# A change to a kernel

A Trainium2 kernel in raw Bass. Each change is traced through the code before it is run; then its result is given, and at the end why.

## The inputs

The reference program's inputs, by name, type and shape:

~~~text
x: float32 [16, 56, 256]
ctx_2048: float32 [16, 1500, 256]
L0_attn_w_qkv: float32 [768, 256]
L0_attn_w_out: float32 [256, 256]
L0_attn_w_c1: float32 [64, 256]
L0_attn_w_c2: float32 [1, 64]
L0_xattn_wq: float32 [256, 256]
L0_xattn_bq: float32 [256]
L0_xattn_wkv: float32 [512, 256]
L0_xattn_bkv: float32 [512]
L0_xattn_wp: float32 [256, 256]
L0_xattn_bp: float32 [256]
L0_ffn_gate_w: float32 [256, 8]
L0_ffn_gate_b: float32 [8]
L0_ffn_w1: float32 [8, 256, 1024]
L0_ffn_b1: float32 [8, 1024]
L0_ffn_w2: float32 [8, 1024, 256]
L0_ffn_b2: float32 [8, 256]
~~~

## The kernel

This version passes the check below. Parts that the changes do not touch are left out, as marked.

~~~python
from contextlib import ExitStack
import numpy as np
import concourse.bass as bass
from concourse import mybir
ALU = mybir.AluOpType
ACT = mybir.ActivationFunctionType
AX = mybir.AxisListType
F32 = mybir.dt.float32
F32R = mybir.dt.float32r
BF16 = mybir.dt.bfloat16
F16 = mybir.dt.float16
U32 = mybir.dt.uint32
I32 = mybir.dt.int32
B, S, D = 16, 56, 256
M = 1500
H, DH = 16, 16
E, F = 8, 1024
P = 128
CH = D // P
SP = 64
TILES = B * SP // P
HG = P // DH
PD = 2 * DH
KS = 3 * PD
KA = KS + 2
PAIRS = H // 2
QW = 2 * S
VW = DH + 1
CHUNKS, MC = 3, 500
MT = 125
TPC = MC // MT
UNITS = 4 * CHUNKS
FT = F // P
EARLY_W1, EARLY_W2 = 6, 3
A_STEPS = 15
GT = 2 * B * S // P + E - 1
DUMP = GT * P
EPS = 1e-5
ROUND = 12582912.0
SHIFT = 4096.0
MASKED = -1e30
BANK_S = 0
BANK_T = 3
BANK_O = 5
BANK_KV = 6
XG_BANK, Y_BANK = 0, 1
H_BANK, TH_BANK = 2, 4
BANK_A = 7
def decoder_layer(nc, x_tok, x_T, ctx_T, w_qkv_T, w_out_T, wq, bq_row, w_kv_T, bk_col, bv_row, wp, bp_row,
                  gate_w, gate_b_row, w1, b1, w2, b2, rope_cos, rope_sin, head_mask, pair_mask, causal, ident, iota_row, sel,
                  before, valid, dump, iota_tiles, out):
    with ExitStack() as ctx:
        def sb(name, shape, dt=F32):
            return ctx.enter_context(nc.sbuf_tensor(name, shape, dt))[:]
        def sem(name):
            return ctx.enter_context(nc.semaphore(name))
        ps = ctx.enter_context(nc.psum_tensor("ps", [P, 8, 512], F32))
# ... lines 58 to 73 left out
        o_all = sb("o_all", [P, TILES, D])
# ... lines 75 to 78 left out
        e_tab = sb("e_tab", [P, GT], I32)
# ... lines 80 to 87 left out
        def sb(name, shape, dt=F32):
            return attention.enter_context(nc.sbuf_tensor(name, shape, dt))[:]
# ... lines 90 to 170 left out
        w_rs = sm[:, 2 * CH:3 * CH, 0:2]
        attention.close()
        sb = whole
        w1_sb = sb("w1_sb", [P, E, CH, F])
        w2_sb = sb("w2_sb", [P, E, FT, D])
        hT = sb("hT", [P, FT, P])
        sm8 = sb("sm8", [P, 16, TILES, E])
        e_cmp = sb("e_cmp", [P, GT, E])
        e_sum = sb("e_sum", [P, GT])
        oh16 = sb("oh16", [P, TILES, E], BF16)
        idx8 = sb("idx8", [P, TILES, E], U32)
        st8 = sb("st8", [P, TILES, 6])
        mv8 = sb("mv8", [P, TILES, 2])
        xg = sb("xg", [P, D])
        xgT = sb("xgT", [P, CH, P])
        b1_row = sb("b1_row", [P, F])
        b2_row = sb("b2_row", [P, D])
        hb = sb("hb", [P, F])
        hg = sb("hg", [P, F])
        y_sb = sb("y_sb", [P, D])
        got = w1_sb[:, 0:2].rearrange("p e c f -> p (e c f)").rearrange("p (k t n) -> p k t n", k=2, t=TILES)
        kv_in = sem("kv_in")
        dec_in = sem("dec_in")
        small_in = sem("small_in")
        x_in = sem("x_in")
        ctx_in = [sem(f"ctx_in{k}") for k in range(2)]
        out_done = sem("out_done")
# ... lines 198 to 276 left out
        p_dve = sem("p_dve")
        p_pe = sem("p_pe")
        p_act = sem("p_act")
        w_in = [sem(f"w_in{e}") for e in range(E)]
        w_late = [sem(f"w_late{e}") for e in range(E)]
        w_ready = sem("w_ready")
        zeroed = sem("zeroed")
        scattered = sem("scattered")
        xg_in = sem("xg_in")
        b1_in = sem("b1_in")
        b2_in = sem("b2_in")
        y_out = sem("y_out")
        tx_done = sem("tx_done")
        xgT_done = sem("xgT_done")
        m1_done = sem("m1_done")
        hb_done = sem("hb_done")
        gelu_done = sem("gelu_done")
        th_done = sem("th_done")
        hT_act = sem("hT_act")
        hT_dve = sem("hT_dve")
        m2_done = sem("m2_done")
        y_ready = sem("y_ready")
        gathered = [sem(f"gathered{t}") for t in range(TILES)]
# ... lines 300 to 303 left out
        f_out = sem("f_out")
        k_dram = nc.dram_tensor("k_dram", (CH, P, 2, MC), F16).ap()
        xs = nc.dram_tensor("xs", (DUMP + 2 * TILES * P, D), F32).ap()
        ys = nc.dram_tensor("ys", (GT * P, D), F32).ap()
        xs_tiles = xs[0:DUMP].rearrange("(g p) n -> g p n", p=P)
        ys_tiles = ys.rearrange("(g p) n -> g p n", p=P)
        FOR_KV = [(wkv_raw, w_kv_T), (bk_sb[:], bk_col), (bv_b[:], bv_row)]
        FOR_DEC = [(wqkv_sb[:], w_qkv_T), (cos_sb[:], rope_cos), (sin_sb[:], rope_sin), (id32[:], ident),
                   (hmask[:], head_mask), (pmask[:], pair_mask), (causal_sb[:], causal), (wout_sb[:], w_out_T)]
        SMALL = [(w_nat[0], wq), (w_nat[1], wp), (bq_b[:], bq_row), (bp_b[:], bp_row), (gw_sb[:], gate_w),
                 (gb_b[:], gate_b_row), (sel_sb[:], sel), (before32, before), (valid_sb[:], valid),
                 (dump_sb[:], dump), (iota_t[:], iota_tiles), (iota8[:], iota_row)]
        ORDER = ((0, 2, 1, 3), (0, 1, 2, 3), (0, 2, 1, 3))
        def unit_slots(slot):
            edges = [0, 2, 3, 5, 6, 8, 9, 11, UNITS]
            us = list(range(edges[slot - 1], edges[slot]))
            return us[:1], us[1:]
        B_SLOTS = {3: 0, 5: 1, 6: 2, 9: 3, 10: 4, 11: 5}
        A_AT = {s: s - 1 if s < 6 else s - 2 for s in range(1, 2 + A_STEPS) if s != 6}
        A_AT_ACT = {s: k for s, k in A_AT.items() if k not in (4, 9)} | {6: 4, 12: 9}
        block = ctx.enter_context(nc.Block())
        at = {}
        @block.vector
        def _(dve):
            V = nc.vector
            def quantise(src, am, s, rs, t1, dst, own, n, rows):
# ... lines 330 to 335 left out
                dve.wait_ge(own, n + 3)
                V.tensor_tensor(t1, src, rs.unsqueeze(2).to_broadcast(shape), ALU.mult).then_inc(own, 1)
                dve.wait_ge(own, n + 4)
                V.tensor_scalar(t1, t1, ROUND, ROUND - 127.0, ALU.add, ALU.max).then_inc(own, 1)
                dve.wait_ge(own, n + 5)
                V.tensor_scalar(dst, t1, ROUND + 127.0, ROUND, ALU.min, ALU.subtract).then_inc(own, 1)
# ... lines 342 to 345 left out
            def weights_to_int8(n):
                quantise(w_nat[n], w_am[:, :, n], w_s[:, :, n], w_rs[:, :, n], w_t[n], w_int[n], set_dve, 2 + 8 * n, CH)
                for c in range(CH):
                    V.tensor_scalar(w_diag[n][:, c], id32[:], w_s[:, c, n:n + 1], None, ALU.mult).then_inc(set_dve, 1)
            def ctx_hi_step(b, j, c, first=False):
                k = (CHUNKS * j + c) % 2
                dve.wait_ge(ctx_in[k], 8 * (CHUNKS * b + c - k) + 16)
                if not first:
                    dve.wait_ge(unit_done, 4 * (CHUNKS * b + c - 1))
                V.tensor_copy(ctx_hi[:, k], ctx_raw[:, k]).then_inc(ctx_hi_done, 1)
            def unit_step(b, par, u):
                c, g = u // 4, ORDER[u // 4][u % 4]
                if g < 2:
                    dve.wait_ge(unit_done, UNITS * b + u + 1)
                    dve.wait_ge(k_hi_done, 2 * (CHUNKS * b + c) + g + 1)
                    V.scalar_tensor_tensor(k_two[:, g, 1], ps[:, BANK_KV, 0:MC], bk_sb[:, g:g + 1], k_two[:, g, 0],
                                           ALU.add, ALU.subtract).then_inc(unit_out, 1)
            def max_step(b, p):
                n = PAIRS * b + p + 1
                dve.wait_ge(s_done, n)
                V.tensor_reduce(negmax[0:QW], ps[0:QW, BANK_S:BANK_S + CHUNKS, 0:MC], AX.XY, ALU.max,
                                negate=True).then_inc(max_done, 1)
                dve.wait_ge(max_done, n)
                V.tensor_scalar(nm_row[0:QW, KS:KS + 1], negmax[0:QW], 1.0 / SHIFT, None, ALU.mult).then_inc(nm_hi_done, 1)
                dve.wait_ge(nm_hi_done, n)
                V.scalar_tensor_tensor(nm_row[0:QW, KS + 1:KA], negmax[0:QW], 1.0 / SHIFT, nm_row[0:QW, KS:KS + 1],
                                       ALU.mult, ALU.subtract).then_inc(nm_lo_done, 1)
# ... lines 373 to 461 left out
            def kbd_part(j):
                dve.wait_ge(a_qkT_done, 1)
                for g in range(CH):
                    V.tensor_tensor(a_kbd[:, j, g], a_qkT[:, CH + g, SP * j:SP * j + SP].unsqueeze(1).to_broadcast([P, HG, SP]),
                                    hmask[:].unsqueeze(2).to_broadcast([P, HG, SP]), ALU.mult).then_inc(a_kbd_done, 1)
            def b_step(k, t):
                if k == 2:
                    dve.wait_ge(b_p_done, t + 1)
                    V.scalar_tensor_tensor(b_y, ps[:, BANK_A, 0:D], b_s[:], swp_b[:], ALU.mult, ALU.mult).then_inc(b_sum, 1)
                elif k == 5:
                    dve.wait_ge(b_gate_done, t + 1)
                    V.tensor_tensor(lg_all[:, bass.ds(t, 1)].rearrange("p a e -> p (a e)"), ps[:, BANK_A, 0:E], gb_b[:],
                                    ALU.add).then_inc(b_lg_done, 1)
                    dve.wait_ge(b_x2_kept, t + 1)
# ... lines 476 to 505 left out
            def unit_steps(b, j, us, ctx_on):
                for u in us:
                    unit_step(b, j, u)
                    if u % 4 == 3:
                        c = u // 4
                        if c == 0:
                            ctx_hi_step(b, j, 2)
                        elif ctx_on:
                            ctx_hi_step(b + 1, 1 - j, c - 1)
# ... lines 515 to 571 left out
            def own(ins):
                ins.then_inc(p_dve, 1)
                n[0] += 1
            def settle():
                dve.wait_ge(p_dve, n[0])
# ... lines 577 to 644 left out
            own(V.tensor_tensor(slot_scatter[:], slot_f, dump_sb[:], ALU.add))
            at["slots"] = n[0]
            own(V.tensor_copy(slot_gather[:], slot_f))
            def bias_step(g, first=False):
                for i in range(2):
                    dve.wait_ge(m1_done, 2 * g + i + 1)
                    if i == 0:
                        dve.wait_ge(b1_in, 16 * (g + 1))
                        if not first:
                            dve.wait_ge(gelu_done, g)
                    V.tensor_tensor(hb[:, 512 * i:512 * i + 512], ps[:, H_BANK + i], b1_row[:, 512 * i:512 * i + 512],
                                    ALU.add).then_inc(hb_done, 1)
            def around(g, left=GT, first=False):
                dve.wait_ge(th_done, 2 * g + 2)
                V.tensor_copy(hT[:, 4:8], ps[:, TH_BANK + 1].rearrange("p (f n) -> p f n", f=4)).then_inc(hT_dve, 1)
                if left > 1:
                    bias_step(g + 1)
                dve.wait_ge(m2_done, g + 1)
                dve.wait_ge(b2_in, 16 * (g + 1))
                if not first:
                    dve.wait_ge(y_out, 16 * g)
                V.tensor_tensor(y_sb[:], ps[:, Y_BANK, 0:D], b2_row[:], ALU.add).then_inc(y_ready, 1)
            bias_step(0, True)
            around(0, first=True)
            with dve.Fori(1, GT - 3) as g:
                around(g)
            for left in (3, 2, 1):
                around(GT - left, left)
            def normalise(t):
                dve.wait_ge(f_rstd, t + 1)
                V.tensor_scalar(o_all[:, t], acc[:, t], mv8[:, t, 0:1], sm[:, 5, t:t + 1],
                                ALU.subtract, ALU.mult).then_inc(f_out, 1)
            for t in range(TILES):
                dve.wait_ge(gathered[t], 32)
                for k in range(2):
                    V.scalar_tensor_tensor(acc[:, t], got[:, k, t], comb[:, k, t:t + 1], acc[:, t], ALU.mult, ALU.add).then_inc(f_sum, 1)
                    dve.wait_ge(f_sum, 2 * t + k + 1)
                V.bn_stats(st8[:, t], acc[:, t]).then_inc(f_stat, 1)
                dve.wait_ge(f_stat, 2 * t + 1)
                V.bn_aggr(mv8[:, t], st8[:, t]).then_inc(f_stat, 1)
                dve.wait_ge(f_stat, 2 * t + 2)
                V.tensor_scalar(sm[:, 4, t:t + 1], mv8[:, t, 1:2], EPS, None, ALU.add).then_inc(f_var, 1)
                if t >= 3:
                    normalise(t - 3)
# ... lines 689 to 691 left out
        def _(sp):
            for dst, src in FOR_KV:
                sp.dma_start(dst, src[:]).then_inc(kv_in, 16)
            def load_x(t, first=False):
                if not first:
                    sp.wait_ge(a_y_done, t)
                sp.dma_start(a_x[:], x_tok[bass.ds(t, 1)].rearrange("a p n -> (a p) n")).then_inc(x_in, 16)
                sp.dma_start(a_xT[:], x_T[bass.ds(t, 1)].rearrange("a p c n -> (a p) c n")).then_inc(x_in, 16)
            def load_ctx(b, j, c, first=False):
                if not first:
                    sp.wait_ge(ctx_lo_done, CHUNKS * b + c - 1)
                sp.dma_start(ctx_raw[:, (CHUNKS * j + c) % 2], ctx_T[bass.ds(b, 1), c].rearrange("a p c n -> (a p) c n")).then_inc(ctx_in[(CHUNKS * j + c) % 2], 16)
            def k_chunk(b, par, c, ctx_next):
                for g in range(CH):
                    sp.wait_ge(unit_out, UNITS * b + 4 * c + ORDER[c].index(g) + 1)
                    sp.dma_start(k_dram[g], k_two[:, g]).then_inc(k_out[g], 16)
                    sp.wait_ge(k_out[g], 16 * (CHUNKS * b + c + 1))
                    for i, part in enumerate((0, 1, 0)):
                        sp.dma_start(k_st[PD * i:PD * i + PD, par, 4 * g:4 * g + 4, MC * c:MC * c + MC],
                                     k_dram[g, :, part].rearrange("(r d) n -> d r n", r=4)).then_inc(k_in[g], 16)
                    if g == 0 and ctx_next is not None:
                        load_ctx(ctx_next[0], ctx_next[1], c)
# ... lines 714 to 722 left out
            sp.dma_start(k_st[KS:KA].rearrange("p a r n -> p (a r) n")[:, 1:, 0:M],
                         k_st[KS:KA, 0, 0:1, 0:M].to_broadcast([KA - KS, 2 * PAIRS - 1, M])).then_inc(ones_in, 16)
            k_chunk(0, 0, 0, (1, 1))
            sp.wait_ge(set_pool, 5)
            sp.dma_start(xs_tiles.rearrange("g p n -> p g n"), zeros[:].unsqueeze(1).to_broadcast([P, GT, D])).then_inc(zeroed, 16)
            k_chunk(0, 0, 1, (1, 1))
            k_chunk(0, 0, 2, (1, 1))
# ... lines 730 to 734 left out
            for c in range(CHUNKS):
                k_chunk(B - 1, 1, c, None)
            sp.wait_ge(o_done, B)
            for e in range(EARLY_W1):
                sp.dma_start(w1_sb[:, e], w1[e]).then_inc(w_in[e], 16)
            sp.wait_ge(b_lg_done, TILES)
            sp.wait_ge(b_x2_kept, TILES)
            for e in range(EARLY_W2):
                sp.dma_start(w2_sb[:, e], w2[e]).then_inc(w_in[e], 16)
            def load_xg(g):
                sp.dma_start(xg[:], xs_tiles[bass.ds(g, 1)].rearrange("a p n -> (a p) n")).then_inc(xg_in, 16)
            def load_b1(g):
                e = sp.value_load(e_tab[0:1, bass.ds(g, 1)], min_val=0, max_val=E - 1)
                sp.dma_start(b1_row[:], b1[bass.ds(e, 1)].to_broadcast([P, F])).then_inc(b1_in, 16)
            def load_b2(g):
                e = sp.value_load(e_tab[0:1, bass.ds(g, 1)], min_val=0, max_val=E - 1)
                sp.dma_start(b2_row[:], b2[bass.ds(e, 1)].to_broadcast([P, D])).then_inc(b2_in, 16)
            sp.wait_ge(p_dve, at["tiles known"])
            load_b1(0)
            load_b2(0)
            sp.wait_ge(scattered, 16 * 2 * TILES)
            load_xg(0)
            sp.wait_ge(tx_done, 1)
            load_xg(1)
            sp.wait_ge(hb_done, 2)
            load_b1(1)
            sp.wait_ge(tx_done, 2)
            load_xg(2)
            def around(g, left=GT):
                if left > 2:
                    sp.wait_ge(hb_done, 2 * g + 4)
                    load_b1(g + 2)
                if left > 3:
                    sp.wait_ge(tx_done, g + 3)
                    load_xg(g + 3)
                sp.wait_ge(y_ready, g + 1)
                sp.dma_start(ys_tiles[bass.ds(g, 1)].rearrange("a p n -> (a p) n"), y_sb[:]).then_inc(y_out, 16)
                if left > 1:
                    load_b2(g + 1)
            with sp.Fori(0, GT - 3) as g:
                around(g)
            for left in (3, 2, 1):
                around(GT - left, left)
            for t in range(TILES):
                sp.wait_ge(f_out, t + 1)
                for j in range(2):
                    sp.dma_start(out[2 * t + j], o_all[SP * j:SP * j + S, t]).then_inc(out_done, 16)
            sp.wait_ge(out_done, 16 * B)
        @block.gpsimd
        def _(pool):
            nc.gpsimd.memset(ones[:], 1.0).then_inc(set_pool, 1)
            nc.gpsimd.memset(neg_half[:], -0.5).then_inc(set_pool, 1)
            nc.gpsimd.memset(a_vb[:], 0.0).then_inc(set_pool, 1)
            nc.gpsimd.memset(ones16[:], 1.0).then_inc(set_pool, 1)
            nc.gpsimd.memset(zeros[:], 0.0).then_inc(set_pool, 1)
            nc.gpsimd.memset(scan_t[:, :, 0:4], 0.0).then_inc(set_pool, 1)
            nc.gpsimd.memset(scan_e[:, :, 0:4], 0.0).then_inc(set_pool, 1)
            nc.gpsimd.memset(o_all[:], 0.0).then_inc(set_pool, 1)
            nc.gpsimd.memset(nm_row[:], 0.0).then_inc(set_pool, 1)
            nc.gpsimd.memset(k_st[:, :, :, M:M + 4], 0.0).then_inc(set_pool, 1)
            pool.wait_ge(set_pool, 10)
            nc.gpsimd.memset(k_st[KS:KA, 0, 0, 0:M], SHIFT).then_inc(set_pool, 1)
            pool.wait_ge(set_pool, 11)
            nc.gpsimd.memset(v_sb[:, 0, :, :, DH:VW], 1.0).then_inc(set_pool, 1)
            def ctx_lo_step(b, j, c, first=False):
                if not first:
                    pool.wait_ge(unit_done, 4 * (CHUNKS * b + c - 1))
                k = (CHUNKS * j + c) % 2
                pool.wait_ge(ctx_hi_done, CHUNKS * b + c + 1)
                nc.gpsimd.tensor_tensor(ctx_lo[:, k], ctx_raw[:, k], ctx_hi[:, k].bitcast(F32),
                                        ALU.subtract).then_inc(ctx_lo_done, 1)
            def kbd_step(t, batches=(0, 1)):
                pool.wait_ge(a_qkT_done, t + 1)
                for g in range(CH):
                    for j in batches:
                        nc.gpsimd.tensor_tensor(
                            a_kbd[:, j, g],
                            a_qkT[:, CH + g, SP * j:SP * j + SP].unsqueeze(1).to_broadcast([P, HG, SP]),
                            hmask[:].unsqueeze(2).to_broadcast([P, HG, SP]), ALU.mult).then_inc(a_kbd_done, 1)
            def rstd_step(t):
                pool.wait_ge(a_ln, 3 * t + 3)
                nc.gpsimd.tensor_tensor(a_rstd[:], a_ve[:], neg_half[:, 0:1], ALU.pow).then_inc(a_rstd_done, 1)
            def b_rstd_step(t):
                pool.wait_ge(b_ln, 3 * t + 3)
                nc.gpsimd.tensor_tensor(b_rstd[:], b_ve[:], neg_half[:, 0:1], ALU.pow).then_inc(b_rstd_done, 1)
            def qbd_step(t, j, h, first=False):
                if j == 0:
                    pool.wait_ge(a_qlo_done, 2 * t + h + 1)
                if not first and h == 0:
                    pool.wait_ge(st_done, CHUNKS * PAIRS * (2 * t + j - 1))
                nc.gpsimd.tensor_tensor(
                    qbd[0:KS, j, 4 * h:4 * h + 4],
                    q_st[:, 4 * h:4 * h + 4, SP * j:SP * j + S].unsqueeze(2).to_broadcast([KS, 4, 2, S]),
                    pmask[:].unsqueeze(1).unsqueeze(3).to_broadcast([KS, 4, 2, S]), ALU.mult).then_inc(qbd_done, 1)
            ctx_lo_step(0, 0, 1, True)
            pool.wait_ge(dec_in, 16 * len(FOR_DEC))
            nc.gpsimd.tensor_copy(id16[:], id32[:]).then_inc(set_pool, 1)
            nc.gpsimd.tensor_copy(id_f16[:], id32[:, 0:QW]).then_inc(set_pool, 1)
            kbd_step(0, (1,))
            pool.wait_ge(small_in, 16 * len(SMALL))
            nc.gpsimd.tensor_copy(before16[:], before32).then_inc(set_pool, 1)
            ctx_lo_step(0, 0, 2)
            ctx_lo_step(1, 1, 0)
            rstd_step(0)
            pool.wait_ge(set_pe, 5)
            nc.gpsimd.memset(v_sb[:, 1, :, :, DH:VW], 1.0).then_inc(ones_v, 1)
            for j in range(2):
                for h in range(2):
                    qbd_step(0, j, h, True)
            def iteration(it, t_before):
                ctx_lo_step(2 * it + 1, 1, 1)
                kbd_step(it + 1)
# ... lines 847 to 863 left out
            b_rstd_step(TILES - 1)
            pool.wait_ge(zeroed, 16)
            pool.wait_ge(p_dve, at["slots"])
            for t in range(TILES):
                for k in range(2):
                    nc.gpsimd.indirect_dma_start(
                        out=xs, out_offset=bass.IndirectOffsetOnAxis(ap=slot_scatter[:, t, k:k + 1], axis=0),
                        in_=acc[:, t], in_offset=None).then_inc(scattered, 16)
            for e in range(E):
                ahead = e + 1
                if EARLY_W2 <= ahead < E:
                    if ahead >= EARLY_W1:
                        nc.gpsimd.dma_start(w1_sb[:, ahead], w1[ahead]).then_inc(w_late[ahead], 16)
                    nc.gpsimd.dma_start(w2_sb[:, ahead], w2[ahead]).then_inc(w_late[ahead], 16)
                early = (e < EARLY_W1) + (e < EARLY_W2)
                if early:
                    pool.wait_ge(w_in[e], 16 * early)
                if early < 2:
                    pool.wait_ge(w_late[e], 16 * (2 - early))
                nc.gpsimd.memset(w_mark[:, e:e + 1], 0.0).then_inc(w_ready, 1)
            pool.wait_ge(y_out, 16 * GT)
            def last_rstd(t):
                pool.wait_ge(f_var, t + 1)
                nc.gpsimd.tensor_tensor(sm[:, 5, t:t + 1], sm[:, 4, t:t + 1], neg_half[:, 0:1], ALU.pow).then_inc(f_rstd, 1)
            for t in range(TILES):
                for k in range(2):
                    nc.gpsimd.indirect_dma_start(
                        out=got[:, k, t], out_offset=None, in_=ys,
                        in_offset=bass.IndirectOffsetOnAxis(ap=slot_gather[:, t, k:k + 1], axis=0)).then_inc(gathered[t], 16)
                if t >= 3:
                    last_rstd(t - 3)
# ... lines 895 to 897 left out
        def _(act):
            def copy(dst, src):
                return nc.scalar.copy(dst, src)
            def weights_step(n):
                act.wait_ge(set_pe, 2 * n + 2)
                copy((wqqT, wpqT)[n][:], ps[:, BANK_S + n].bitcast(BF16)[:, 0:CH * D].rearrange("p (c n) -> p c n", c=CH)).then_inc(set_act, 1)
                act.wait_ge(set_pe, 2 * n + 3)
                copy((swq_b, swp_b)[n][:], ps[:, BANK_T + n, 0:D]).then_inc(set_act, 1)
            def k_hi_step(b, u):
                c, g = u // 4, ORDER[u // 4][u % 4]
                if not (isinstance(b, int) and b == 0 and c == 0):
                    act.wait_ge(k_in[g], 48 * (CHUNKS * b + c))
                act.wait_ge(unit_done, UNITS * b + u + 1)
                nc.scalar.activation(k_two[:, g, 0], ps[:, BANK_KV, 0:MC], ACT.Identity,
                                     bias=bk_sb[:, g:g + 1]).then_inc(k_hi_done, 1)
            def v_step(b, par, u):
                c, g = u // 4, ORDER[u // 4][u % 4]
                m = TPC * c + 2 * (g - 2)
                act.wait_ge(unit_done, UNITS * b + u + 1)
                copy(v_sb[0:MT, par, m:m + 2, :, 0:DH],
                     ps[0:MT, BANK_KV].rearrange("p (t h d) -> p t h d", t=2, h=H)).then_inc(unit_out, 1)
            def units(b_next, par, us):
                for u in us:
                    if ORDER[u // 4][u % 4] < 2:
                        k_hi_step(b_next, u)
                    else:
                        v_step(b_next, par, u)
            def row_step(b, par, p):
                act.wait_ge(row_done, PAIRS * b + p + 1)
                copy(qbd[KS:KA, par, p], ps[KS:KA, BANK_T:BANK_T + 2, TPC * QW:TPC * QW + S]).then_inc(row_out, 1)
            def exp_step(b, p, g):
                n = CHUNKS * p + g
                act.wait_ge(st_done, CHUNKS * PAIRS * b + n + 1)
                nc.scalar.activation(pT[0:MT, p % 2, TPC * g:TPC * g + TPC],
                                     ps[0:MT, BANK_T + n % 2, 0:TPC * QW].rearrange("p (t n) -> p t n", t=TPC),
                                     ACT.Exp).then_inc(exp_done, 1)
            def oT_step(b, half):
                act.wait_ge(pv_done, PAIRS * b + 4 * half + 4)
                copy(oT_sb[:, 4 * half:4 * half + 4], ps[:, BANK_O, 0:4 * QW].rearrange("p (c n) -> p c n", c=4)).then_inc(oT_done, 1)
# ... lines 937 to 965 left out
            def b_step(k, t):
                if k == 1:
                    act.wait_ge(b_toq_done, t + 1)
                    copy(b_oqT, ps[:, BANK_A].bitcast(BF16)[:, 0:D].rearrange("p (c n) -> p c n", c=CH)).then_inc(b_oqT_done, 1)
                elif k == 4:
                    act.wait_ge(b_tx2_done, t + 1)
                    copy(b_x2T, ps[:, BANK_A, 0:D].rearrange("p (c n) -> p c n", c=CH)).then_inc(b_x2T_done, 1)
                    copy(acc[:, bass.ds(t, 1)].rearrange("p a n -> p (a n)"), b_x2).then_inc(b_x2_kept, 1)
            def batch(b, j, t_next, units_on, t_before):
                for slot in range(1, PAIRS + 1):
# ... lines 976 to 990 left out
                    units(b + 1, 1 - j, late)
            act.wait_ge(kv_in, 16 * len(FOR_KV))
            for k in range(A_STEPS):
                if k < UNITS:
# ... lines 995 to 1006 left out
            for k in range(6):
                b_step(k, TILES - 1)
            act.wait_ge(p_dve, at["gaps"])
            nc.scalar.activation(sm[:, 8], sm[:, 7], ACT.Exp).then_inc(p_act, 1)
            def xgT_step(g):
                act.wait_ge(tx_done, g + 1)
                copy(xgT[:], ps[:, XG_BANK, 0:D].rearrange("p (c n) -> p c n", c=CH)).then_inc(xgT_done, 1)
            def gelu_step(g):
                act.wait_ge(hb_done, 2 * g + 2)
                nc.scalar.activation(hg[:], hb[:], ACT.Gelu_apprx_tanh).then_inc(gelu_done, 1)
            def around(g, left=GT):
                act.wait_ge(th_done, 2 * g + 1)
                copy(hT[:, 0:4], ps[:, TH_BANK].rearrange("p (f n) -> p f n", f=4)).then_inc(hT_act, 1)
                if left > 1:
                    gelu_step(g + 1)
                if left > 2:
                    xgT_step(g + 2)
            xgT_step(0)
            gelu_step(0)
            xgT_step(1)
            with act.Fori(0, GT - 3) as g:
                around(g)
            for left in (3, 2, 1):
                around(GT - left, left)
        @block.tensor
        def _(pe):
            mm = nc.tensor.matmul
            def transpose(dst, src, n):
                return nc.tensor.transpose(dst, src, (id16 if src.dtype == BF16 else id32)[0:n, 0:n])
            def weights_step(n):
# ... lines 1037 to 1043 left out
                pe.wait_ge(set_dve, 2 + 8 * n + 8)
                mm(ps[:, BANK_T + n, 0:D], ones[:], w_diag[n].rearrange("p c n -> p (c n)"), start=True, stop=True).then_inc(set_pe, 1)
            SPLIT = ((0, 0), (0, 1), (1, 0))
            def unit(b, j, u, first=False):
                c, g = u // 4, ORDER[u // 4][u % 4]
                place = (CHUNKS * j + c) % 2
# ... lines 1050 to 1065 left out
                last.then_inc(unit_done, 1)
            def scores(b, j, p, first=False):
                if p % 4 == 0:
                    pe.wait_ge(k_in[p // 4], 48 * CHUNKS * (b + 1))
# ... lines 1070 to 1076 left out
            def shift_row(b, p):
                pe.wait_ge(nm_lo_done, PAIRS * b + p + 1)
                if not (isinstance(b, int) and b == 0 and p == 0):
                    pe.wait_ge(exp_done, CHUNKS * (PAIRS * b + p))
                for hp in range(2):
                    last = mm(ps[0:KA, BANK_T + hp, TPC * QW:TPC * QW + S], nm_row[0:QW], id_f16[0:QW, S * hp:S * hp + S],
                              start=True, stop=True)
                last.then_inc(row_done, 1)
# ... lines 1085 to 1114 left out
            def o_back(b, j):
                pe.wait_ge(oT_done, 2 * b + 2)
                for h in range(H):
                    last = mm(ps[SP * j:SP * j + S, BANK_O, VW * h:VW * h + VW], oT_sb[:, h // 2, S * (h % 2):S * (h % 2) + S],
                              sel_sb[:, 0:VW], start=True, stop=True)
                last.then_inc(o_back_done, 1)
            def a_step(k, t, first=False):
                A = ps[:, BANK_A]
# ... lines 1123 to 1191 left out
            def b_step(k, t, beside=False):
                A = ps[:, BANK_A]
                if k == 1:
                    if beside:
                        pe.wait_ge(a_masked, 2 * t + 6)
                    pe.wait_ge(b_oq_done, t + 1)
                    for c in range(CH):
                        last = transpose(A.bitcast(BF16)[:, P * c:P * c + P], b_oq[:, P * c:P * c + P], P)
                    last.then_inc(b_toq_done, 1)
                elif k == 2:
                    if beside:
                        pe.wait_ge(a_masked, 2 * t + 6)
                    pe.wait_ge(b_oqT_done, t + 1)
                    for c in range(CH):
                        last = mm(A[:, 0:D], b_oqT[:, c], wpqT[:, c], start=(c == 0), stop=(c == CH - 1))
                    last.then_inc(b_p_done, 1)
                elif k == 4:
                    if beside:
                        pe.wait_ge(a_oT_done, t + 3)
                    pe.wait_ge(b_x2_done, t + 1)
                    for c in range(CH):
                        last = transpose(A[:, P * c:P * c + P], b_x2[:, P * c:P * c + P], P)
                    last.then_inc(b_tx2_done, 1)
                elif k == 5:
                    if beside:
                        pe.wait_ge(a_y_done, t + 3)
                    pe.wait_ge(b_x2T_done, t + 1)
                    for c in range(CH):
                        last = mm(A[:, 0:E], b_x2T[:, c], gw_sb[:, c], start=(c == 0), stop=(c == CH - 1))
                    last.then_inc(b_gate_done, 1)
            def b_over(k, t):
                if k in (1, 2, 4, 5):
                    pe.wait_ge({1: b_oqT_done, 2: b_sum, 4: b_x2T_done, 5: b_lg_done}[k], 3 * t + 1 if k == 2 else t + 1)
# ... lines 1225 to 1276 left out
            o_back(B - 1, 1)
            for k in range(6):
                b_step(k, TILES - 1)
            pe.wait_ge(p_dve, at["choices"])
            choices = oh16[:].rearrange("p t e -> p (t e)")
            mm(ps[:, 5, 0:TILES * E], before16[:], choices, start=True, stop=True).then_inc(p_pe, 1)
            mm(ps[:, 6, 0:TILES * E], ones16[:], choices, start=True, stop=True).then_inc(p_pe, 1)
            def expert_of(g):
                e = pe.value_load(e_tab[0:1, bass.ds(g, 1)], min_val=0, max_val=E - 1)
                pe.wait_ge(w_ready, e + 1)
                return e
            def tx(g):
                pe.wait_ge(xg_in, 16 * (g + 1))
                for c in range(CH):
                    last = transpose(ps[:, XG_BANK, P * c:P * c + P], xg[:, P * c:P * c + P], P)
                last.then_inc(tx_done, 1)
            def m1(g, e, i, first=False):
                if i == 0:
                    pe.wait_ge(xgT_done, g + 1)
                if not first:
                    pe.wait_ge(hb_done, 2 * g - 1 + i)
                for c in range(CH):
                    last = mm(ps[:, H_BANK + i], xgT[:, c],
                              w1_sb[:, bass.ds(e, 1), c, 512 * i:512 * i + 512].rearrange("p a n -> p (a n)"),
                              start=(c == 0), stop=(c == CH - 1))
                last.then_inc(m1_done, 1)
            def th(g):
                pe.wait_ge(gelu_done, g + 1)
                for f in range(FT):
                    last = transpose(ps[:, TH_BANK + f // 4, P * (f % 4):P * (f % 4) + P], hg[:, P * f:P * f + P], P)
                    if f % 4 == 3:
                        last.then_inc(th_done, 1)
            def m2(g, e, first=False):
                pe.wait_ge(hT_act, g + 1)
                pe.wait_ge(hT_dve, g + 1)
                if not first:
                    pe.wait_ge(y_ready, g)
                for f in range(FT):
                    last = mm(ps[:, Y_BANK, 0:D], hT[:, f],
                              w2_sb[:, bass.ds(e, 1), f].rearrange("p a n -> p (a n)"), start=(f == 0), stop=(f == FT - 1))
                last.then_inc(m2_done, 1)
            def around(g, left=GT, first=False):
                if left > 1:
                    e_next = expert_of(g + 1)
                    m1(g + 1, e_next, 0)
                th(g)
                if left > 1:
                    m1(g + 1, e_next, 1)
                if left > 2:
                    tx(g + 2)
                m2(g, expert_of(g), first)
            pe.wait_ge(p_dve, at["tiles known"])
            tx(0)
            e0 = expert_of(0)
            m1(0, e0, 0, True)
            m1(0, e0, 1, True)
            tx(1)
            around(0, first=True)
            with pe.Fori(1, GT - 3) as g:
                around(g)
            for left in (3, 2, 1):
                around(GT - left, left)
def dump_rows():
    row, tile, choice = np.ogrid[0:P, 0:TILES, 0:2]
    return np.where(row % SP < S, 0, DUMP + (choice * TILES + tile) * P + row).astype(np.float32)
def tables():
# ... lines 1343 to 1351 left out
    return {"rope_cos": cos, "rope_sin": np.ascontiguousarray(sin_pair), "head_mask": head, "pair_mask": pair, "causal": causal,
            "ident": np.eye(P, dtype=np.float32), "sel": np.tile(np.eye(32, dtype=np.float32), (P // 32, 1)),
# ... lines 1354 to 1357 left out
def kernel(x, ctx_2048, L0_attn_w_qkv, L0_attn_w_out, L0_attn_w_c1, L0_attn_w_c2, L0_xattn_wq, L0_xattn_bq,
# ... lines 1359 to 1362 left out
    def halves(a):
        return a.reshape(-1, P, a.shape[-1]).transpose(1, 0, 2)
    def rows(v):
        return np.broadcast_to(v.reshape(1, -1), (P, v.size))
# ... lines 1367 to 1385 left out
    args = {k: nc.dram_tensor(k, v.shape, mybir.dt.from_np(v.dtype), kind="ExternalInput").ap() for k, v in arrays.items()}
    out = nc.dram_tensor("out", (B, S, D), F32, kind="ExternalOutput").ap()
# ... lines 1388 to 1391 left out
~~~

## The check

Each version is built for the chip and then run in the instruction-level simulator with its race detector on. The run must end, and the outputs must be finite and agree with the reference within bounds. A version can fail by a data race, a semaphore race, a deadlock, NaN or inf, wrong values, a read of memory that it has not written, or a refusal by the build. The simulator fills memory that was never written with NaN and refuses most reads of bytes that still belong to an earlier tile.

## Change 1, to the kernel above

~~~diff
--- before.py
+++ after.py
@@ -31,7 +31,7 @@
 TPC = MC // MT
 UNITS = 4 * CHUNKS
 FT = F // P
-EARLY_W1, EARLY_W2 = 6, 3
+EARLY_W2 = 3
 A_STEPS = 15
 GT = 2 * B * S // P + E - 1
 DUMP = GT * P
@@ -43,8 +43,8 @@
 BANK_T = 3
 BANK_O = 5
 BANK_KV = 6
-XG_BANK, Y_BANK = 0, 1
-H_BANK, TH_BANK = 2, 4
+XG_BANK, B1_BANK = 0, 7
+H_BANK, Y_BANK = 1, 5
 BANK_A = 7
 def decoder_layer(nc, x_tok, x_T, ctx_T, w_qkv_T, w_out_T, wq, bq_row, w_kv_T, bk_col, bv_row, wp, bp_row,
                   gate_w, gate_b_row, w1, b1, w2, b2, rope_cos, rope_sin, head_mask, pair_mask, causal, ident, iota_row, sel,
@@ -171,9 +171,9 @@
         w_rs = sm[:, 2 * CH:3 * CH, 0:2]
         attention.close()
         sb = whole
-        w1_sb = sb("w1_sb", [P, E, CH, F])
+        w1_sb = sb("w1_sb", [P, 2, CH, F])
         w2_sb = sb("w2_sb", [P, E, FT, D])
-        hT = sb("hT", [P, FT, P])
+        hT = sb("hT", [P, 2, FT, P])
         sm8 = sb("sm8", [P, 16, TILES, E])
         e_cmp = sb("e_cmp", [P, GT, E])
         e_sum = sb("e_sum", [P, GT])
@@ -181,14 +181,14 @@
         idx8 = sb("idx8", [P, TILES, E], U32)
         st8 = sb("st8", [P, TILES, 6])
         mv8 = sb("mv8", [P, TILES, 2])
-        xg = sb("xg", [P, D])
-        xgT = sb("xgT", [P, CH, P])
-        b1_row = sb("b1_row", [P, F])
-        b2_row = sb("b2_row", [P, D])
-        hb = sb("hb", [P, F])
-        hg = sb("hg", [P, F])
-        y_sb = sb("y_sb", [P, D])
-        got = w1_sb[:, 0:2].rearrange("p e c f -> p (e c f)").rearrange("p (k t n) -> p k t n", k=2, t=TILES)
+        xg = sb("xg", [P, 2, D])
+        xgT = sb("xgT", [P, 2, CH, P])
+        b1_nat = sb("b1_nat", [E * FT, P])
+        b1_col = sb("b1_col", [P, E, FT])
+        b2_all = sb("b2_all", [P, E, D])
+        y_sb = sb("y_sb", [P, 2, D])
+        warm = sb("warm", [P, 1])
+        got = w1_sb.rearrange("p e c f -> p (e c f)").rearrange("p (k t n) -> p k t n", k=2, t=TILES)
         kv_in = sem("kv_in")
         dec_in = sem("dec_in")
         small_in = sem("small_in")
@@ -278,7 +278,7 @@
         p_pe = sem("p_pe")
         p_act = sem("p_act")
         w_in = [sem(f"w_in{e}") for e in range(E)]
-        w_late = [sem(f"w_late{e}") for e in range(E)]
+        w1_in = sem("w1_in")
         w_ready = sem("w_ready")
         zeroed = sem("zeroed")
         scattered = sem("scattered")
@@ -289,11 +289,9 @@
         tx_done = sem("tx_done")
         xgT_done = sem("xgT_done")
         m1_done = sem("m1_done")
-        hb_done = sem("hb_done")
+        b1_T = sem("b1_T")
+        b1_out = sem("b1_out")
         gelu_done = sem("gelu_done")
-        th_done = sem("th_done")
-        hT_act = sem("hT_act")
-        hT_dve = sem("hT_dve")
         m2_done = sem("m2_done")
         y_ready = sem("y_ready")
         gathered = [sem(f"gathered{t}") for t in range(TILES)]
@@ -645,31 +643,30 @@
             own(V.tensor_tensor(slot_scatter[:], slot_f, dump_sb[:], ALU.add))
             at["slots"] = n[0]
             own(V.tensor_copy(slot_gather[:], slot_f))
-            def bias_step(g, first=False):
-                for i in range(2):
-                    dve.wait_ge(m1_done, 2 * g + i + 1)
-                    if i == 0:
-                        dve.wait_ge(b1_in, 16 * (g + 1))
-                        if not first:
-                            dve.wait_ge(gelu_done, g)
-                    V.tensor_tensor(hb[:, 512 * i:512 * i + 512], ps[:, H_BANK + i], b1_row[:, 512 * i:512 * i + 512],
-                                    ALU.add).then_inc(hb_done, 1)
-            def around(g, left=GT, first=False):
-                dve.wait_ge(th_done, 2 * g + 2)
-                V.tensor_copy(hT[:, 4:8], ps[:, TH_BANK + 1].rearrange("p (f n) -> p f n", f=4)).then_inc(hT_dve, 1)
-                if left > 1:
-                    bias_step(g + 1)
+            def xgT_step(g, par):
+                dve.wait_ge(tx_done, g + 1)
+                V.tensor_copy(xgT[:, par], ps[:, XG_BANK, 0:D].rearrange("p (c n) -> p c n", c=CH)).then_inc(xgT_done, 1)
+            def y_step(g, par, first=False):
+                e = dve.value_load(e_tab[0:1, bass.ds(g, 1)], min_val=0, max_val=E - 1)
                 dve.wait_ge(m2_done, g + 1)
-                dve.wait_ge(b2_in, 16 * (g + 1))
                 if not first:
-                    dve.wait_ge(y_out, 16 * g)
-                V.tensor_tensor(y_sb[:], ps[:, Y_BANK, 0:D], b2_row[:], ALU.add).then_inc(y_ready, 1)
-            bias_step(0, True)
-            around(0, first=True)
-            with dve.Fori(1, GT - 3) as g:
-                around(g)
-            for left in (3, 2, 1):
-                around(GT - left, left)
+                    dve.wait_ge(y_out, 16 * (g - 1))
+                V.tensor_tensor(y_sb[:, par], ps[:, Y_BANK + par, 0:D], b2_all[:, bass.ds(e, 1)].rearrange("p a n -> p (a n)"),
+                                ALU.add).then_inc(y_ready, 1)
+            xgT_step(0, 0)
+            xgT_step(1, 1)
+            dve.wait_ge(b2_in, 16)
+            xgT_step(2, 0)
+            y_step(0, 0, True)
+            xgT_step(3, 1)
+            y_step(1, 1, True)
+            with dve.Fori(0, (GT - 5) // 2) as it:
+                for par in range(2):
+                    xgT_step(2 * it + 4 + par, par)
+                    y_step(2 * it + 2 + par, par)
+            xgT_step(GT - 1, 0)
+            for g in range(GT - 3, GT):
+                y_step(g, g % 2)
             def normalise(t):
                 dve.wait_ge(f_rstd, t + 1)
                 V.tensor_scalar(o_all[:, t], acc[:, t], mv8[:, t, 0:1], sm[:, 5, t:t + 1],
@@ -735,51 +732,39 @@
             for c in range(CHUNKS):
                 k_chunk(B - 1, 1, c, None)
             sp.wait_ge(o_done, B)
-            for e in range(EARLY_W1):
-                sp.dma_start(w1_sb[:, e], w1[e]).then_inc(w_in[e], 16)
             sp.wait_ge(b_lg_done, TILES)
             sp.wait_ge(b_x2_kept, TILES)
+            sp.dma_start(b1_nat[:], b1.rearrange("e (f p) -> (e f) p", p=P)).then_inc(b1_in, 16)
             for e in range(EARLY_W2):
                 sp.dma_start(w2_sb[:, e], w2[e]).then_inc(w_in[e], 16)
-            def load_xg(g):
-                sp.dma_start(xg[:], xs_tiles[bass.ds(g, 1)].rearrange("a p n -> (a p) n")).then_inc(xg_in, 16)
-            def load_b1(g):
+            sp.dma_start(b2_all[:], b2.unsqueeze(0).to_broadcast([P, E, D])).then_inc(b2_in, 16)
+            def load_w1(g, par):
                 e = sp.value_load(e_tab[0:1, bass.ds(g, 1)], min_val=0, max_val=E - 1)
-                sp.dma_start(b1_row[:], b1[bass.ds(e, 1)].to_broadcast([P, F])).then_inc(b1_in, 16)
-            def load_b2(g):
-                e = sp.value_load(e_tab[0:1, bass.ds(g, 1)], min_val=0, max_val=E - 1)
-                sp.dma_start(b2_row[:], b2[bass.ds(e, 1)].to_broadcast([P, D])).then_inc(b2_in, 16)
+                sp.dma_start(w1_sb[:, par], w1[bass.ds(e, 1)].rearrange("a p c n -> (a p) c n")).then_inc(w1_in, 16)
             sp.wait_ge(p_dve, at["tiles known"])
-            load_b1(0)
-            load_b2(0)
+            load_w1(0, 0)
+            load_w1(1, 1)
+            def load_xg(g, par):
+                sp.dma_start(xg[:, par], xs_tiles[bass.ds(g, 1)].rearrange("a p n -> (a p) n")).then_inc(xg_in, 16)
+            def store_y(g, par):
+                sp.wait_ge(y_ready, g + 1)
+                sp.dma_start(ys_tiles[bass.ds(g, 1)].rearrange("a p n -> (a p) n"), y_sb[:, par]).then_inc(y_out, 16)
             sp.wait_ge(scattered, 16 * 2 * TILES)
-            load_xg(0)
+            load_xg(0, 0)
+            load_xg(1, 1)
             sp.wait_ge(tx_done, 1)
-            load_xg(1)
-            sp.wait_ge(hb_done, 2)
-            load_b1(1)
-            sp.wait_ge(tx_done, 2)
-            load_xg(2)
-            def around(g, left=GT):
-                if left > 2:
-                    sp.wait_ge(hb_done, 2 * g + 4)
-                    load_b1(g + 2)
-                if left > 3:
-                    sp.wait_ge(tx_done, g + 3)
-                    load_xg(g + 3)
-                sp.wait_ge(y_ready, g + 1)
-                sp.dma_start(ys_tiles[bass.ds(g, 1)].rearrange("a p n -> (a p) n"), y_sb[:]).then_inc(y_out, 16)
-                if left > 1:
-                    load_b2(g + 1)
-            with sp.Fori(0, GT - 3) as g:
-                around(g)
-            for left in (3, 2, 1):
-                around(GT - left, left)
-            for t in range(TILES):
-                sp.wait_ge(f_out, t + 1)
-                for j in range(2):
-                    sp.dma_start(out[2 * t + j], o_all[SP * j:SP * j + S, t]).then_inc(out_done, 16)
-            sp.wait_ge(out_done, 16 * B)
+            load_xg(2, 0)
+            with sp.Fori(0, (GT - 3) // 2) as it:
+                for par in range(2):
+                    sp.wait_ge(m1_done, 4 * it + 2 + 2 * par)
+                    load_w1(2 * it + 2 + par, par)
+                    sp.wait_ge(tx_done, 2 * it + 2 + par)
+                    load_xg(2 * it + 3 + par, 1 - par)
+                    store_y(2 * it + par, par)
+            sp.wait_ge(m1_done, 2 * GT - 4)
+            load_w1(GT - 1, 0)
+            for g in range(GT - 3, GT):
+                store_y(g, g % 2)
         @block.gpsimd
         def _(pool):
             nc.gpsimd.memset(ones[:], 1.0).then_inc(set_pool, 1)
@@ -869,17 +854,10 @@
                     nc.gpsimd.indirect_dma_start(
                         out=xs, out_offset=bass.IndirectOffsetOnAxis(ap=slot_scatter[:, t, k:k + 1], axis=0),
                         in_=acc[:, t], in_offset=None).then_inc(scattered, 16)
+            for e in range(EARLY_W2, E):
+                nc.gpsimd.dma_start(w2_sb[:, e], w2[e]).then_inc(w_in[e], 16)
             for e in range(E):
-                ahead = e + 1
-                if EARLY_W2 <= ahead < E:
-                    if ahead >= EARLY_W1:
-                        nc.gpsimd.dma_start(w1_sb[:, ahead], w1[ahead]).then_inc(w_late[ahead], 16)
-                    nc.gpsimd.dma_start(w2_sb[:, ahead], w2[ahead]).then_inc(w_late[ahead], 16)
-                early = (e < EARLY_W1) + (e < EARLY_W2)
-                if early:
-                    pool.wait_ge(w_in[e], 16 * early)
-                if early < 2:
-                    pool.wait_ge(w_late[e], 16 * (2 - early))
+                pool.wait_ge(w_in[e], 16)
                 nc.gpsimd.memset(w_mark[:, e:e + 1], 0.0).then_inc(w_ready, 1)
             pool.wait_ge(y_out, 16 * GT)
             def last_rstd(t):
@@ -1008,26 +986,28 @@
                 b_step(k, TILES - 1)
             act.wait_ge(p_dve, at["gaps"])
             nc.scalar.activation(sm[:, 8], sm[:, 7], ACT.Exp).then_inc(p_act, 1)
-            def xgT_step(g):
-                act.wait_ge(tx_done, g + 1)
-                copy(xgT[:], ps[:, XG_BANK, 0:D].rearrange("p (c n) -> p c n", c=CH)).then_inc(xgT_done, 1)
-            def gelu_step(g):
-                act.wait_ge(hb_done, 2 * g + 2)
-                nc.scalar.activation(hg[:], hb[:], ACT.Gelu_apprx_tanh).then_inc(gelu_done, 1)
-            def around(g, left=GT):
-                act.wait_ge(th_done, 2 * g + 1)
-                copy(hT[:, 0:4], ps[:, TH_BANK].rearrange("p (f n) -> p f n", f=4)).then_inc(hT_act, 1)
-                if left > 1:
-                    gelu_step(g + 1)
-                if left > 2:
-                    xgT_step(g + 2)
-            xgT_step(0)
-            gelu_step(0)
-            xgT_step(1)
-            with act.Fori(0, GT - 3) as g:
-                around(g)
-            for left in (3, 2, 1):
-                around(GT - left, left)
+            act.wait_ge(b1_T, 1)
+            copy(b1_col[:].rearrange("p e f -> p (e f)"), ps[:, B1_BANK, 0:E * FT]).then_inc(b1_out, 1)
+            act.wait_ge(b1_out, 1)
+            nc.scalar.activation(warm[:], b1_col[:, 0, 0:1], ACT.Gelu_apprx_tanh)
+            def gelu_step(g, par, first=False):
+                e = act.value_load(e_tab[0:1, bass.ds(g, 1)], min_val=0, max_val=E - 1)
+                if not first:
+                    act.wait_ge(m2_done, g - 1)
+                for i in range(2):
+                    act.wait_ge(m1_done, 2 * g + i + 1)
+                    for q in range(4):
+                        last = nc.scalar.activation(hT[:, par, 4 * i + q], ps[:, H_BANK + 2 * par + i, P * q:P * q + P],
+                                                    ACT.Gelu_apprx_tanh,
+                                                    bias=b1_col[:, bass.ds(e, 1), 4 * i + q:4 * i + q + 1].rearrange("p a n -> p (a n)"))
+                    last.then_inc(gelu_done, 1)
+            act.wait_ge(p_dve, at["tiles known"])
+            gelu_step(0, 0, True)
+            gelu_step(1, 1, True)
+            with act.Fori(0, (GT - 3) // 2) as it:
+                for par in range(2):
+                    gelu_step(2 * it + 2 + par, par)
+            gelu_step(GT - 1, 0)
         @block.tensor
         def _(pe):
             mm = nc.tensor.matmul
@@ -1277,6 +1257,8 @@
             o_back(B - 1, 1)
             for k in range(6):
                 b_step(k, TILES - 1)
+            pe.wait_ge(b1_in, 16)
+            transpose(ps[:, B1_BANK, 0:E * FT], b1_nat[:], E * FT).then_inc(b1_T, 1)
             pe.wait_ge(p_dve, at["choices"])
             choices = oh16[:].rearrange("p t e -> p (t e)")
             mm(ps[:, 5, 0:TILES * E], before16[:], choices, start=True, stop=True).then_inc(p_pe, 1)
@@ -1285,57 +1267,56 @@
                 e = pe.value_load(e_tab[0:1, bass.ds(g, 1)], min_val=0, max_val=E - 1)
                 pe.wait_ge(w_ready, e + 1)
                 return e
-            def tx(g):
+            def tx(g, par):
                 pe.wait_ge(xg_in, 16 * (g + 1))
+                pe.wait_ge(xgT_done, g)
                 for c in range(CH):
-                    last = transpose(ps[:, XG_BANK, P * c:P * c + P], xg[:, P * c:P * c + P], P)
+                    last = transpose(ps[:, XG_BANK, P * c:P * c + P], xg[:, par, P * c:P * c + P], P)
                 last.then_inc(tx_done, 1)
-            def m1(g, e, i, first=False):
-                if i == 0:
-                    pe.wait_ge(xgT_done, g + 1)
+            def m1(g, par, first=False):
+                pe.wait_ge(w1_in, 16 * (g + 1))
+                pe.wait_ge(xgT_done, g + 1)
+                for i in range(2):
+                    if not first:
+                        pe.wait_ge(gelu_done, 2 * g - 3 + i)
+                    for q in range(4):
+                        f = 4 * i + q
+                        for c in range(CH):
+                            last = mm(ps[:, H_BANK + 2 * par + i, P * q:P * q + P],
+                                      w1_sb[:, par, c, P * f:P * f + P], xgT[:, par, c],
+                                      start=(c == 0), stop=(c == CH - 1))
+                    last.then_inc(m1_done, 1)
+            def m2(g, par, first=False):
+                e = expert_of(g)
                 if not first:
-                    pe.wait_ge(hb_done, 2 * g - 1 + i)
-                for c in range(CH):
-                    last = mm(ps[:, H_BANK + i], xgT[:, c],
-                              w1_sb[:, bass.ds(e, 1), c, 512 * i:512 * i + 512].rearrange("p a n -> p (a n)"),
-                              start=(c == 0), stop=(c == CH - 1))
-                last.then_inc(m1_done, 1)
-            def th(g):
-                pe.wait_ge(gelu_done, g + 1)
+                    pe.wait_ge(y_ready, g - 1)
                 for f in range(FT):
-                    last = transpose(ps[:, TH_BANK + f // 4, P * (f % 4):P * (f % 4) + P], hg[:, P * f:P * f + P], P)
-                    if f % 4 == 3:
-                        last.then_inc(th_done, 1)
-            def m2(g, e, first=False):
-                pe.wait_ge(hT_act, g + 1)
-                pe.wait_ge(hT_dve, g + 1)
-                if not first:
-                    pe.wait_ge(y_ready, g)
-                for f in range(FT):
-                    last = mm(ps[:, Y_BANK, 0:D], hT[:, f],
+                    if f % 4 == 0:
+                        pe.wait_ge(gelu_done, 2 * g + f // 4 + 1)
+                    last = mm(ps[:, Y_BANK + par, 0:D], hT[:, par, f],
                               w2_sb[:, bass.ds(e, 1), f].rearrange("p a n -> p (a n)"), start=(f == 0), stop=(f == FT - 1))
                 last.then_inc(m2_done, 1)
-            def around(g, left=GT, first=False):
-                if left > 1:
-                    e_next = expert_of(g + 1)
-                    m1(g + 1, e_next, 0)
-                th(g)
-                if left > 1:
-                    m1(g + 1, e_next, 1)
-                if left > 2:
-                    tx(g + 2)
-                m2(g, expert_of(g), first)
             pe.wait_ge(p_dve, at["tiles known"])
-            tx(0)
-            e0 = expert_of(0)
-            m1(0, e0, 0, True)
-            m1(0, e0, 1, True)
-            tx(1)
-            around(0, first=True)
-            with pe.Fori(1, GT - 3) as g:
-                around(g)
-            for left in (3, 2, 1):
-                around(GT - left, left)
+            tx(0, 0)
+            m1(0, 0, True)
+            tx(1, 1)
+            m1(1, 1, True)
+            tx(2, 0)
+            m2(0, 0, True)
+            m1(2, 0)
+            tx(3, 1)
+            m2(1, 1, True)
+            with pe.Fori(0, (GT - 5) // 2) as it:
+                for par in range(2):
+                    m1(2 * it + 3 + par, 1 - par)
+                    tx(2 * it + 4 + par, par)
+                    m2(2 * it + 2 + par, par)
+            m1(GT - 2, 1)
+            tx(GT - 1, 0)
+            m2(GT - 3, 0)
+            m1(GT - 1, 0)
+            m2(GT - 2, 1)
+            m2(GT - 1, 0)
 def dump_rows():
     row, tile, choice = np.ogrid[0:P, 0:TILES, 0:2]
     return np.where(row % SP < S, 0, DUMP + (choice * TILES + tile) * P + row).astype(np.float32)
~~~

### Trace

**Step 1. Hunks in order.**
- Constants: `EARLY_W1` goes. `B1_BANK` = 7, `H_BANK` = 1, `Y_BANK` = 5, and `TH_BANK` goes.
- Buffers: `w1_sb` shrinks from 8 experts to 2 slots. `hT`, `xg`, `xgT` and `y_sb` get 2 slots. `b1_nat`, `b1_col`, `b2_all` and `warm` are new. `b1_row`, `b2_row`, `hb` and `hg` go. `got` covers all of `w1_sb`.
- Semaphores: `w1_in`, `b1_T` and `b1_out` are new. `w_late`, `hb_done`, `th_done`, `hT_act` and `hT_dve` go.
- Vector: `xgT_step`, and `y_step` with banks 5 and 6.
- Sync: `w1` is streamed per tile, `xg` is double-buffered, `y` stores alternate slots, and the block's tail is replaced.
- GpSimd: late `w2` loads count on `w_in[e]`.
- Scalar: `b1` is copied out of PSUM, and Gelu runs from PSUM into `hT`.
- Tensor: one `b1` transpose, `m1` gives a transposed result, and there is a new schedule.

**Step 2. Trip counts.** `GT` = 2·16·56/128 + 7 = 21. The Sync loop makes 9 trips: `load_w1` 2..19, `load_xg` 3..20, `store_y` 0..17. The tail adds `load_w1(20, 0)` and stores 18..20. The Tensor loop makes 8 trips: `m1` 3..18, `tx` 4..19, `m2` 2..17, and its tail gives `m1` 19 and 20, `tx` 20, `m2` 18..20. Vector covers `xgT` 0..20 and `y` 0..20. Scalar covers `gelu` 0..20. Each index occurs once, and slot parity agrees with `g % 2`.

**Step 3. Is there a cycle of waits?** In the first trip Sync waits `m1_done` ≥ 2 and issues `w1` tile 2, waits `tx_done` ≥ 2 and issues `xg` tile 3, then waits `y_ready` ≥ 1. `m1(2)` needs `w1_in` 48 and `gelu_done` 1 and 2, all supplied earlier. `y_step(0)` follows `xgT_step(2)`, and Tensor runs `tx(2)` before `m2(0)`. In a middle trip, it = 4, par = 0, `m1_done` ≥ 18 means `m1(8)` is done, and slot 0 is refilled for tile 10. At the end `m1_done` ≥ 38 means `m1(18)` is done, then tile 20 goes to slot 0. No cycle is seen.

**Step 4. Slot reuse.** `gelu_step(g)` waits `m2_done` ≥ g − 1, so `m2(g-2)` has finished reading `hT[par]`. `m1` waits `gelu_done` ≥ 2g − 3 + i, the Gelu of tile g − 2 on that bank. `xgT_step(g)` waits `tx_done` ≥ g + 1, and `tx(g)` stands after `m1(g-1)` in Tensor's program. The Trainium skill's TensorE page says matmuls start and complete in program order, so `xgT[par]` is free. `tx(g)` waits `xgT_done` ≥ g for bank 0. `m2` waits `y_ready` ≥ g − 1 for its bank.

**Step 5. Banks and operands.** `H_BANK + 2 * par + i` gives banks 1, 2 and 3, 4. `XG_BANK` is 0, and Y takes 5 and 6. Bank 7 takes the `b1` transpose after the last gate matmul. Can it meet Vector's logits read of bank 7? Sync loads `b1_nat` only after `sp.wait_ge(b_lg_done, TILES)`, and Tensor waits `b1_in`. That is ordered.

Banks 5 and 6 also hold the routing matmuls. `m2(0)` passes through `w_ready`, which GpSimd raises after `at["slots"]`.

Several `start=True` groups in one bank run one after another on disjoint columns, and each is finished before the next clears the bits. The transpose takes [64, 128] to [128, 64] with a 64-wide identity. The Gelu bias is a [P, 1] SBUF operand. The mathematics of `m1` is w1ᵀ·x per 128 rows, which matches `b1_col` laid out as (e f).

**Step 6. Who writes the new buffers before they are read?** `b1_col` is written by the copy after `b1_T`, and `act.wait_ge(b1_out, 1)` precedes `warm`. `b2_all` is covered by `dve.wait_ge(b2_in, 16)`. `e_tab` reads on Scalar follow `at["tiles known"]`; on Vector they follow `tx_done`, which Tensor raises after that same wait. Placement over the closed attention buffers rests on left-out declarations and is not judged. Allocation shrinks by about 48 KiB in `w1_sb` and grows much less elsewhere.

**Step 7. Can each DMA wait be met only by its own DMA?** The printed code before the change keeps one group in flight per semaphore. `load_xg(1)` came after `tx_done` ≥ 1, and `y_step` waited `y_out` ≥ 16·g, all earlier stores. The context loads use two semaphores, `ctx_in[k]`.

Now Sync issues `load_w1(0, 0)` and `load_w1(1, 1)` with no wait between, both `.then_inc(w1_in, 16)`. Tensor waits `pe.wait_ge(w1_in, 16 * (g + 1))`, so `m1(0)` starts at 16. The Trainium skill's DMA page says a DMA's 16 increments come from engines that finish independently, that a queue does not order completion, and that two DMAs in flight on one semaphore can let the first wait pass early. Ten increments of tile 0 and six of tile 1 reach 16 while part of `w1_sb[:, 0]` is not there. No other wait lies between the loads and `m1(0)` that proves tile 0 landed. This stays open.

**Step 8. The same pattern elsewhere.** `load_xg(0, 0)` and `load_xg(1, 1)` are also back to back on `xg_in`, and `tx(0)` waits 16. For `y_out`, `y_step(2)` waits `y_out` ≥ 16 while stores 0 and 1 may both be in flight, since store 1 only needs `y_ready` ≥ 2. In the loop `load_w1(3, 1)` can be issued while tile 2 is still landing, as `m1_done` ≥ 4 speaks of tile 1 only. So three semaphores carry mixed counts.

**Step 9. The removed tail of the Sync block.** The old lines `sp.dma_start(out[2 * t + j], o_all[...])` and `sp.wait_ge(out_done, 16 * B)` are deleted, and the added lines end with `store_y(g, g % 2)`. Is there another writer of `out`? No added line names it, and the old stores were the ones for all 16 batches. Vector still normalises into `o_all` and raises `f_out`, which nothing printed now waits on. So `out` in DRAM is left as it was allocated, which the simulator fills with NaN. This is a second fault, seen when the outputs are checked after the run.

**Step 10. Late `w2` and the gather.** Each `w_in[e]` now carries one DMA and one wait of 16, which is clean. `got` reuses `w1_sb` after `y_out` ≥ 16·21, when every `m1` is done. These places close.

**Step 11. Weighing.** Two faults stand. The mixed counts on `w1_in` and `xg_in` arise at the first tile on every schedule, since neither pair of loads has a wait between. They would be met by the race detector during the run. The missing stores to `out` are certain too but show only at the end, as NaN in the result. The forecast is a semaphore race first, with NaN in the output as the alternative if the detector lets same-queue DMAs share a count.

Verdict before the run: it fails with a semaphore race (chance of passing: 3 in 100).

### Result

The version failed with a semaphore race.

~~~text
SemaphoreRace: PE (I-14807) waits for semaphore $203 xg_in >= 16, which can be met by SP (I-2749) (incremented it to 16) and also by SP (I-2750) (incremented it to 32): on hardware the wait may pass after either.
~~~

## Trying a fix

Step 8 found it: SP (I-2749) and SP (I-2750) match `load_xg(0, 0)` and `load_xg(1, 1)`, and PE (I-14807) is the wait in `tx(0, 0)` on $203 `xg_in` >= 16. Steps 7 to 9 name its siblings `w1_in`, `y_out` and the lost stores.

~~~diff
--- before.py
+++ after.py
@@ -279,12 +279,12 @@
         p_act = sem("p_act")
         w_in = [sem(f"w_in{e}") for e in range(E)]
-        w1_in = sem("w1_in")
+        w1_in = [sem(f"w1_in{k}") for k in range(2)]
         w_ready = sem("w_ready")
         zeroed = sem("zeroed")
         scattered = sem("scattered")
-        xg_in = sem("xg_in")
+        xg_in = [sem(f"xg_in{k}") for k in range(2)]
         b1_in = sem("b1_in")
         b2_in = sem("b2_in")
-        y_out = sem("y_out")
+        y_out = [sem(f"y_out{k}") for k in range(2)]
         tx_done = sem("tx_done")
         xgT_done = sem("xgT_done")
@@ -651,5 +651,5 @@
                 dve.wait_ge(m2_done, g + 1)
                 if not first:
-                    dve.wait_ge(y_out, 16 * (g - 1))
+                    dve.wait_ge(y_out[par], 8 * (g - par))
                 V.tensor_tensor(y_sb[:, par], ps[:, Y_BANK + par, 0:D], b2_all[:, bass.ds(e, 1)].rearrange("p a n -> p (a n)"),
                                 ALU.add).then_inc(y_ready, 1)
@@ -741,13 +741,13 @@
             def load_w1(g, par):
                 e = sp.value_load(e_tab[0:1, bass.ds(g, 1)], min_val=0, max_val=E - 1)
-                sp.dma_start(w1_sb[:, par], w1[bass.ds(e, 1)].rearrange("a p c n -> (a p) c n")).then_inc(w1_in, 16)
+                sp.dma_start(w1_sb[:, par], w1[bass.ds(e, 1)].rearrange("a p c n -> (a p) c n")).then_inc(w1_in[par], 16)
             sp.wait_ge(p_dve, at["tiles known"])
             load_w1(0, 0)
             load_w1(1, 1)
             def load_xg(g, par):
-                sp.dma_start(xg[:, par], xs_tiles[bass.ds(g, 1)].rearrange("a p n -> (a p) n")).then_inc(xg_in, 16)
+                sp.dma_start(xg[:, par], xs_tiles[bass.ds(g, 1)].rearrange("a p n -> (a p) n")).then_inc(xg_in[par], 16)
             def store_y(g, par):
                 sp.wait_ge(y_ready, g + 1)
-                sp.dma_start(ys_tiles[bass.ds(g, 1)].rearrange("a p n -> (a p) n"), y_sb[:, par]).then_inc(y_out, 16)
+                sp.dma_start(ys_tiles[bass.ds(g, 1)].rearrange("a p n -> (a p) n"), y_sb[:, par]).then_inc(y_out[par], 16)
             sp.wait_ge(scattered, 16 * 2 * TILES)
             load_xg(0, 0)
@@ -766,4 +766,9 @@
             for g in range(GT - 3, GT):
                 store_y(g, g % 2)
+            for t in range(TILES):
+                sp.wait_ge(f_out, t + 1)
+                for j in range(2):
+                    sp.dma_start(out[2 * t + j], o_all[SP * j:SP * j + S, t]).then_inc(out_done, 16)
+            sp.wait_ge(out_done, 16 * B)
         @block.gpsimd
         def _(pool):
@@ -860,5 +865,6 @@
                 pool.wait_ge(w_in[e], 16)
                 nc.gpsimd.memset(w_mark[:, e:e + 1], 0.0).then_inc(w_ready, 1)
-            pool.wait_ge(y_out, 16 * GT)
+            pool.wait_ge(y_out[0], 16 * ((GT + 1) // 2))
+            pool.wait_ge(y_out[1], 16 * (GT // 2))
             def last_rstd(t):
                 pool.wait_ge(f_var, t + 1)
@@ -1269,5 +1275,5 @@
                 return e
             def tx(g, par):
-                pe.wait_ge(xg_in, 16 * (g + 1))
+                pe.wait_ge(xg_in[par], 8 * (g - par) + 16)
                 pe.wait_ge(xgT_done, g)
                 for c in range(CH):
@@ -1275,5 +1281,5 @@
                 last.then_inc(tx_done, 1)
             def m1(g, par, first=False):
-                pe.wait_ge(w1_in, 16 * (g + 1))
+                pe.wait_ge(w1_in[par], 8 * (g - par) + 16)
                 pe.wait_ge(xgT_done, g + 1)
                 for i in range(2):
~~~

Each slot gets its own semaphore, and its next DMA is issued only after the wait on the previous one: through `tx_done`, `m1_done` or `y_ready`. The final `y_out` counts are 176 and 160, for 11 and 10 stores. The restored tail writes `out`. Three more semaphores replace many removed ones. The main risk is a fault beyond the first tile that the early stop hid, such as buffers placed over attention storage; the printed orders look sound. Chance of passing: 85 in 100.

The patched version passed the check.

The pass confirms that one semaphore per slot closes the reported race and that the placement raises no fault in the simulator; the patched version was not run on a chip. It cures the fault, and both slots may still load together, so nothing of the change is given up. The hunks for `w1_in`, `y_out` and the restored stores to `out` were not run alone, so no run proves the need for each. The printed code shows no further place to mend.

## Why change 1 failed

The rule is in the Trainium skill's DMA page: a DMA's 16 increments come from engines that finish independently, so two DMAs in flight on one semaphore can let the earlier wait pass too soon.

In the kernel before the change `sp.wait_ge(tx_done, 1)` stood before `load_xg(1)`, so the first count was already used.

By the same page a chip could be harmed, since `xg[:, 0]` could be read stale.

The trace in hindsight. The forecast of a semaphore race was right. Step 7 decided it by the counting rule, on `w1_in`; step 8 applied the rule to the reported pair.

Step 7 has one false name: "`y_step` waited `y_out` ≥ 16·g". Before the change that wait stood in Vector's `around`. The value is right.

The counts recompute: 9 and 8 trips, 18 and 38 for `m1_done`, 48 KiB.

Step 6 left placement to unprinted declarations, and the patched version passed with it unchanged. Step 9's NaN in `out` was not run; the deleted stores are back in the patched version. The result settles that the detector objects when two DMAs of one queue can be in flight together on one semaphore and a wait asks only for the first one's 16.

To carry over. When a change double-buffers a DMA target, check whether two DMAs on one semaphore can now be in flight before a wait that counts only the first is met. If so, give each slot its own semaphore and count, make the wait ask for both DMAs, or issue the second only after the wait on the first.
